# A change to a kernel

A Trainium2 kernel in raw Bass. Each change is traced through the code before it is run; then its result is given, and at the end why.

## The inputs

From the reference program:

~~~python
kernel_name = 'mk_adj_preln_d2_adj_r2_103d2d'
_drawn_inputs = setup_inputs
def setup_inputs(seed: int=0):
    np.random.seed(seed)
    _w = jnp.asarray
    def _rec_inputs():
        import jax
        import jax.numpy as jnp
        _gk = jax.random.key(seed)
        x = -0.000929 + 1 * jax.random.normal(jax.random.fold_in(_gk, 1), (4096, 128), jnp.float32)
        _w = (1.0 + jnp.arange(4096, dtype=jnp.float32)) ** (-0.5)
        _w = _w / _w.mean()
        _pij = jnp.clip(0.000976562 * _w[:, None] * _w[None, :], 0.0, 1.0)
        _a = jax.random.uniform(jax.random.fold_in(_gk, 2), (4096, 4096)) < _pij
        _a = jnp.logical_or(_a, jnp.eye(4096, dtype=bool))
        _af = _a.astype(jnp.float32)
        adj = _af
        return (x, adj)
    x, adj = _rec_inputs()
    def _L0_gnn_setup():
        import jax, jax.numpy as jnp
        import numpy as np
        N = 4096
        D = 128
        EDGE_P = 0.005
        key = jax.random.key(seed)
        kx, ka, kb = jax.random.split(key, 3)
        x = jax.random.normal(kx, (N, D), dtype=jnp.float32)
        adj = (jax.random.uniform(ka, (N, N)) < EDGE_P).astype(jnp.float32)
        adj = jnp.maximum(adj, jnp.eye(N, dtype=jnp.float32))
        beta = jax.random.uniform(kb, (1,), dtype=jnp.float32)
        return {'x': x, 'adj': adj, 'beta': beta}
    _L0_gnn_all = _L0_gnn_setup()
    _L0_gnn_in = {k: v for k, v in _L0_gnn_all.items() if k in ('beta',)}
    del _L0_gnn_all
    def _L1_gnn_setup():
        import jax, jax.numpy as jnp
        import numpy as np
        key = jax.random.key(seed)
        k1, k2, k3, k4 = jax.random.split(key, 4)
        n, in_dim, out_dim = (8192, 128, 128)
        h = jax.random.normal(k1, (n, in_dim), dtype=jnp.float32)
        adj = jax.random.uniform(k2, (n, n), dtype=jnp.float32)
        W_self = jax.random.normal(k3, (in_dim, out_dim), dtype=jnp.float32) * (1.0 / np.sqrt(in_dim))
        W_neigh = jax.random.normal(k4, (in_dim, out_dim), dtype=jnp.float32) * (1.0 / np.sqrt(in_dim))
        return {'h': h, 'adj': adj, 'W_self': W_self, 'W_neigh': W_neigh}
    _L1_gnn_all = _L1_gnn_setup()
    _L1_gnn_in = {k: v for k, v in _L1_gnn_all.items() if k in ('W_self', 'W_neigh')}
    del _L1_gnn_all
    return {'x': x, 'adj': adj, 'L0_gnn_beta': _L0_gnn_in['beta'], 'L1_gnn_W_self': _L1_gnn_in['W_self'], 'L1_gnn_W_neigh': _L1_gnn_in['W_neigh']}
def setup_inputs(seed=0):
    import zlib
    import numpy as np
    out = dict(_drawn_inputs(seed))
    spreads = {}
    factors = {}
    for name, (base, spread) in spreads.items():
        noise = np.random.default_rng([zlib.crc32(name.encode()), seed]).standard_normal(out[name].shape)
        drawn = base * np.exp(spread * noise) if base else spread * noise
        out[name] = jnp.asarray(drawn.astype(out[name].dtype))
    for name, factor in factors.items():
        out[name] = (out[name] * factor).astype(out[name].dtype)
    return out
~~~

## The kernel

This version passes the check below. Lines that stand in the diff are not repeated here, as marked.

~~~python
import concourse.bass as bass
from concourse import mybir
from contextlib import ExitStack
def gnn_program(nc, x_in, adj_in, beta_in, w_self_in, w_neigh_in, out):
    fp32, fp16, bf16, fp8 = mybir.dt.float32, mybir.dt.float16, mybir.dt.bfloat16, mybir.dt.float8e4
    u8 = mybir.dt.uint8
    ALU, ACT = mybir.AluOpType, mybir.ActivationFunctionType
    N, D = x_in.shape
    P = 128
    T = N // P
    ROWS = 512
    TPS = ROWS // P
    NS = N // ROWS
    PAIRS = T // 2
# ... lines 15 to 20 stand in the diff
    LN2 = 0.6931471805599453
    MASK = 2.0 ** 30
    EPS = 1e-5
    FP8_ONE, FP8_MINUS_ONE = 0x38, 0xB8
    TW = 2 * D + 1
    x_v = x_in.rearrange("(t p) d -> p t d", p=P)
    out_v = out.rearrange("(t p) d -> p t d", p=P)
    adj_v = adj_in.rearrange("(t p) j -> p t j", p=P)
    ctx = ExitStack()
    with ctx:
        def sb(name, shape, dt):
            return ctx.enter_context(nc.sbuf_tensor(name, shape, dt))
        def sem(name):
            return ctx.enter_context(nc.semaphore(name))
        adj_tb = sb("adj_t", [P, NS * T * ROWS], u8)
        x_sb = sb("x_sb", [P, T * D], fp32)
        table = sb("table", [P, T * TW], fp16)
        unit_t = sb("unit_t", [P, 2 * N], fp16)
        stage = sb("stage", [P, 2 * TPS * PW], fp32)
        adjm1b = sb("adjm1", [P, 2 * TPS * 2 * P], u8)
        e_hi = sb("e_hi", [P, 2 * 2 * ROWS], fp16)
        e_lo = sb("e_lo", [P, 2 * 2 * ROWS], fp16)
        acc_sb = sb("acc_sb", [P, TPS * TW], fp32)
        small = sb("small", [P, 48], fp32)
        scales2 = sb("scales2", [P, 2 * T], fp32)
        mask_id = sb("mask_id", [P, P], bf16)
        mean_h = sb("mean_h", [P, D], fp32)
        zeros_w = sb("zeros_w", [P, P], fp16)
        ps = ctx.enter_context(nc.psum_tensor("ps", [P, 8, 512], fp32))
        adj_t = adj_tb[:, :].bitcast(fp8)
        adjm1 = adjm1b[:, :].bitcast(fp8)
        room = [0]
        def early(count, dt):
            size = count * (2 if dt == fp16 else 4)
            ap = adj_t[:, room[0]:room[0] + size].bitcast(dt)
            room[0] += size
            return ap
        h_f = early(T * D, fp32)
        u_f = early(T * D, fp32)
        stats = early(T * 6, fp32)
        mv = early(T * 2, fp32)
        ident = early(P, fp32)
        ones_w = early(P, fp16)
        var_e, rstd, scale_h, bias_h, norm2, norm2_g, rnorm = [early(T, fp32) for _ in range(7)]
        neg_half = small[:, 32:40]
# ... lines 66 to 76 stand in the diff
        exp_bias = small[:, 3:4]
        b_sq = small[:, 4:5]
        b_zero = small[:, 5:6]
        b_inv = small[:, 6:7]
        b_keep = small[:, 7:8]
        b_pos = small[:, 8:9]
        no_edge = small[:, 12:16]
        den_s = small[:, 16:20]
        rden = small[:, 20:24]
        stats2 = small[:, 24:30]
# ... lines 87 to 92 stand in the diff
        acc_v = acc_sb[:, :].rearrange("p (t w) -> p t w", w=TW)
        XP = 4
        TX = T // XP
        s_x = [sem(f"x_loaded{i}") for i in range(XP)]
        s_beta = sem("beta_loaded")
        s_w = sem("weights_loaded")
        s_stage = [sem(f"stage_loaded{i}") for i in range(2)]
        s_out = sem("out_stored")
        s_ident = sem("ident_ready")
        s_first = sem("constants_ready")
        s_maskid = sem("mask_identity_ready")
        s_step = sem("dve_step")
        s_var = sem("variance_ready")
        s_rstd = sem("rstd_ready")
        s_scales = sem("scales_ready")
        s_h = sem("h_ready")
        s_norm2 = sem("norm2_ready")
        s_rnorm = sem("rnorm_ready")
        s_unit = sem("unit_ready")
        s_tp = sem("transposed")
# ... lines 113 to 119 stand in the diff
        s_ehi = sem("exp_hi_ready")
        s_exp = sem("exp_ready")
        s_elo = sem("exp_lo_ready")
        s_adjt = sem("adj_t_ready")
        s_pvhi = sem("pv_high_done")
        s_pvlo = sem("pv_low_done")
        s_evac = sem("acc_evacuated")
        s_den = sem("denominator_step")
        s_rows = sem("rows_step")
        s_pool_waited = sem("pool_waited")
        s_dve_waited = sem("dve_waited")
        s_var2 = sem("variance2_ready")
        s_pool2 = sem("pool_step2")
        s_rs2 = sem("scales2_ready")
        s_h2 = sem("h2_ready")
        s_hh2 = sem("table2_high_ready")
        s_tab2 = sem("table2_ready")
        s_ident2 = sem("ident2_ready")
# ... lines 138 to 143 stand in the diff
        s_res = sem("result_ready")
        RS = 8
        CREDIT = 2
        ONE = 1
# ... lines 148 to 158 stand in the diff
                        sp.wait_ge(s_adjm1, s * PAIRS + q * 4 + (2 * i - 4 + 2 + CREDIT_ADJ))
                        sp.dma_start(stage[:, i * TPS * PW:(i + 1) * TPS * PW].rearrange("p (t c) -> p t c", c=PW),
# ... lines 161 to 168 stand in the diff
                             x_sb[:, g * ROWS:(g + 1) * ROWS].rearrange("p (t d) -> p t d", d=D)).then_inc(s_out, 16)
            sp.wait_ge(s_out, 16 * NS)
        @block.gpsimd
        def _(pool):
            pool.memset(c_scale, HS).then_inc(s_first, 1)
            pool.memset(c_minus, -1.0).then_inc(s_first, 1)
            pool.memset(neg_half, -0.5).then_inc(s_first, 1)
            pool.memset(ident, 0.0).then_inc(s_ident, 1)
            pool.memset(ones_w, 1.0).then_inc(s_first, 1)
            pool.memset(zeros_w[:, :], 0.0).then_inc(s_first, 1)
            pool.memset(tab_v[:, :, 2 * D:TW], 1.0).then_inc(s_first, 1)
            pool.wait_ge(s_ident, 1)
            pool.affine_select(out=ident, in_=ident, compare_op=ALU.not_equal, fill=1.0, base=0,
                               pattern=[[-1, P]], channel_multiplier=1).then_inc(s_ident, 1)
            pool.wait_ge(s_first, 3)
            hv = h_f.rearrange("p (t d) -> p t d", d=D)
            def low_parts(g):
                a, b = g * TPS, (g + 1) * TPS
# ... lines 187 to 203 stand in the diff
                dst = adjm1b[:, half * TPS * 2 * P:(half + 1) * TPS * 2 * P].rearrange("p (t c) -> p t c", c=2 * P)
                pool.tensor_scalar(dst, src[:, :, half * 2 * P:(half + 1) * 2 * P], -FP8_MINUS_ONE, FP8_MINUS_ONE,
                                   ALU.mult, ALU.add).then_inc(s_adjm1, 1)
            def scales_of_x2(s):
                var, mean = var2[:, s * TPS:(s + 1) * TPS], mean2[:, s * TPS:(s + 1) * TPS]
                at = s * 3
                pool.wait_ge(s_var2, (s + 1) * TPS)
                pool.tensor_tensor(var, var, neg_half[:, 0:TPS], ALU.pow).then_inc(s_pool2, 1)
                pool.wait_ge(s_pool2, at + 1)
                pool.tensor_tensor(var, var, c_scale, ALU.mult).then_inc(s_pool2, 1)
                pool.wait_ge(s_pool2, at + 2)
                pool.tensor_tensor(mean, mean, var, ALU.mult).then_inc(s_pool2, 1)
                pool.wait_ge(s_pool2, at + 3)
                pool.tensor_tensor(mean, mean, c_minus, ALU.mult).then_inc(s_rs2, 1)
            for s in range(NS):
                with pool.Fori(0, PAIRS // UNROLL) as k:
                    for u in range(UNROLL):
                        if u % 2 == 0:
                            pool.wait_ge(s_stage[u // 2], (k + (s * (PIECES // 2) + 1)) * 16)
                        pool.wait_ge(s_scores, k * UNROLL + (s * PAIRS + u - 1 + CREDIT))
                        pool.sem_inc(s_pool_waited, 1)
                        convert(u)
                if s >= 2:
                    scales_of_x2(s - 2)
            scales_of_x2(NS - 2)
            pool.wait_ge(s_adjm1, NS * PAIRS + CREDIT_ADJ)
            pool.memset(ident2, 0.0).then_inc(s_ident2, 1)
            pool.wait_ge(s_ident2, 1)
            pool.affine_select(out=ident2, in_=ident2, compare_op=ALU.not_equal, fill=1.0, base=0,
                               pattern=[[-1, P]], channel_multiplier=1).then_inc(s_ident2, 1)
            scales_of_x2(NS - 1)
        @block.scalar
        def _(act):
            act.preload_act_table(ACT.Exp)
            def unit_high(g):
                act.wait_ge(s_tp, g + 1)
                act.activation(unit_t[:, g * ROWS:(g + 1) * ROWS], ps[:, 4 + g % 4, :], ACT.Copy).then_inc(s_uhi, 1)
            for i in range(XP):
                act.wait_ge(s_scales, i + 1)
# ... lines 243 to 258 stand in the diff
                        n = s * PAIRS + k * UNROLL + u
                        bank = 4 + 2 * (u % 2)
                        hi = e_hi[:, (u % 2) * 2 * ROWS:(u % 2 + 1) * 2 * ROWS]
                        sc = ps[:, bank:bank + 2, :].rearrange("p a b -> p (a b)")
                        act.wait_ge(s_scores, n + 1 + CREDIT)
                        act.wait_ge(s_pvhi, n - 1 + CREDIT)
                        act.wait_ge(s_adjt, n - 1 + CREDIT)
                        act.activation(hi, sc, ACT.Exp, bias=exp_bias, scale=exp_scale).then_inc(s_ehi, 1)
                        act.activation(sc, sc, ACT.Exp, bias=exp_bias, scale=exp_scale).then_inc(s_exp, 1)
            for t in range(T):
                if t % TPS == 0:
                    act.wait_ge(s_rs2, t // TPS + 1)
# ... lines 271 to 282 stand in the diff
            def then(ins):
                steps[0] += 1
                ins.then_inc(s_step, 1)
                dve.wait_ge(s_step, steps[0])
            mv_v = mv.rearrange("p (t c) -> p t c", c=2)
            def variances(i):
                dve.wait_ge(s_x[i], 16)
                for t in range(i * TX, (i + 1) * TX):
                    last = dve.bn_stats(stats[:, t * 6:(t + 1) * 6], x_sb[:, t * D:(t + 1) * D])
                then(last)
                for t in range(i * TX, (i + 1) * TX):
                    last = dve.bn_aggr(mv[:, t * 2:(t + 1) * 2], stats[:, t * 6:(t + 1) * 6])
                then(last)
                dve.tensor_scalar(var_e[:, i * TX:(i + 1) * TX], mv_v[:, i * TX:(i + 1) * TX, 1], EPS, None,
                                  ALU.add).then_inc(s_var, 1)
            def scales(i):
                part = slice(i * TX, (i + 1) * TX)
                dve.wait_ge(s_rstd, i + 1)
                then(dve.tensor_scalar(scale_h[:, part], rstd[:, part], HS, None, ALU.mult))
                dve.scalar_tensor_tensor(bias_h[:, part], mv_v[:, part, 0], -1.0, scale_h[:, part],
                                         ALU.mult, ALU.mult).then_inc(s_scales, 1)
            def norms(i):
                part = slice(i * TX, (i + 1) * TX)
                for t in range(i * TX, (i + 1) * TX):
                    dve.wait_ge(s_h, t + 1)
                    last = dve.tensor_tensor_reduce(
                        out=u_f[:, t * D:(t + 1) * D], in0=h_f[:, t * D:(t + 1) * D], in1=h_f[:, t * D:(t + 1) * D],
# ... lines 310 to 320 stand in the diff
                                  unit_t[:, g * ROWS:(g + 1) * ROWS], ALU.subtract).then_inc(s_ulo, 1)
            dve.sem_inc(s_adjm1, CREDIT_ADJ)
            dve.sem_inc(s_pvhi, CREDIT)
            dve.sem_inc(s_pvlo, CREDIT)
            dve.sem_inc(s_adjt, CREDIT)
# ... lines 326 to 335 stand in the diff
            then(dve.tensor_scalar(b_keep, b_sq, 1e-36, None, ALU.is_gt))
            then(dve.scalar_tensor_tensor(beta_s, beta, b_keep, b_zero, ALU.mult, ALU.add))
            then(dve.reciprocal(b_inv, beta_s))
            then(dve.tensor_scalar(exp_scale, beta_s, 1.0 / (HS * HS), None, ALU.mult))
            then(dve.tensor_scalar(b_pos, beta, 0.0, None, ALU.max))
# ... lines 341 to 370 stand in the diff
                ne, den, r = no_edge[:, 0:1], den_s[:, 0:1], rden[:, 0:1]
                if step == 0:
                    dve.wait_ge(s_evac, done + ONE)
                    dve.tensor_scalar(ne, acc(2 * D, 1), 0.0, None, ALU.is_equal).then_inc(s_rows, 1)
                    after(1)
                    dve.scalar_tensor_tensor(den, acc(2 * D, 1), HS, ne, ALU.mult, ALU.add).then_inc(s_rows, 1)
                    after(2)
                    dve.reciprocal(r, den).then_inc(s_rows, 1)
                if step == 1:
                    after(3)
                    dve.scalar_tensor_tensor(x_row, acc(0, D), r, x_row, ALU.mult, ALU.add).then_inc(s_rows, 1)
                if step == 2:
                    after(4)
                    dve.scalar_tensor_tensor(x_row, acc(D, D), r, x_row, ALU.mult, ALU.add).then_inc(s_rows, 1)
                    after(5)
                    dve.scalar_tensor_tensor(x_row, mean_h[:, :], ne, x_row, ALU.mult, ALU.add).then_inc(s_rows, 1)
                if step == 3:
                    after(6)
                    dve.bn_stats(stats2, x_row).then_inc(s_rows, 1)
                    after(7)
                    dve.sem_inc(s_dve_waited, 1)
                    dve.bn_aggr(mv2, stats2).then_inc(s_rows, 1)
                    after(8)
                    dve.tensor_copy(mean_dst, mv2[:, 0:1])
                    dve.tensor_scalar(var_dst, mv2[:, 1:2], EPS, None, ALU.add).then_inc(s_var2, 1)
            with dve.Fori(0, NS) as s:
                with dve.Fori(0, PAIRS // UNROLL) as k:
                    for u in range(UNROLL):
                        n = s * PAIRS + k * UNROLL + u
                        bank = 4 + 2 * (u % 2)
                        sl = slice((u % 2) * 2 * ROWS, (u % 2 + 1) * 2 * ROWS)
                        dve.wait_ge(s_ehi, n + 1)
                        dve.tensor_scalar(adj_tb[:, bass.ds(s * T * ROWS + k * UNROLL * 2 * ROWS + u * 2 * ROWS, 2 * ROWS)],
                                          e_hi[:, sl], 0.0, FP8_ONE, ALU.is_gt, ALU.mult).then_inc(s_adjt, 1)
                        dve.wait_ge(s_exp, n + 1)
                        dve.wait_ge(s_pvlo, n - 1 + CREDIT)
                        dve.tensor_tensor(e_lo[:, sl], ps[:, bank:bank + 2, :].rearrange("p a b -> p (a b)"),
                                          e_hi[:, sl], ALU.subtract).then_inc(s_elo, 1)
                        with dve.If(s > 0):
                            prev = nc.s_assert_within(s - 1, 0, NS - 2,
                                skip_runtime_bounds_check_because="the branch is taken from the second supertile on")
                            finish_rows(u, s, x_sb[:, bass.ds(prev * ROWS + k * D, D)],
                                        lambda at, size: acc_sb[:, bass.ds(k * TW + at, size)],
# ... lines 414 to 419 stand in the diff
                a, b = g * TPS, (g + 1) * TPS
                dve.wait_ge(s_h2, (g + 1) * TPS)
                dve.tensor_copy(tab_v[:, a:b, D:2 * D], h2_v[:, a:b, :]).then_inc(s_hh2, 1)
# ... lines 423 to 442 stand in the diff
                                             ALU.mult)
                then(last)
# ... lines 445 to 453 stand in the diff
            for g in range(NS):
                pe.wait_ge(s_unit, (g + 1) * TPS)
                if g >= 4:
                    pe.wait_ge(s_ulo, g - 3)
                for t in range(TPS):
                    at = (g * TPS + t) * D
                    last = pe.transpose(ps[:, 4 + g % 4, t * P:(t + 1) * P], u_f[:, at:at + D], ident)
                last.then_inc(s_tp, 1)
            pe.wait_ge(s_ulo, NS)
            pe.wait_ge(s_maskid, 1)
            def scores(s, pair, par, n):
                pe.wait_ge(s_elo, n - 1 + CREDIT)
                pe.wait_ge(s_adjm1, n + 1 + CREDIT_ADJ)
                for c in range(2):
                    dst = ps[:, 4 + 2 * par + c, :]
                    ch = pair * (2 * P) + c * P
                    hi_j, lo_j = unit_t[:, bass.ds(ch, P)], unit_t[:, bass.ds(N + ch, P)]
                    hi_i, lo_i = unit_t[:, bass.ds(s * ROWS, ROWS)], unit_t[:, bass.ds(N + s * ROWS, ROWS)]
                    pe.matmul(dst, lo_j, hi_i, start=True, stop=False)
                    pe.matmul(dst, hi_j, lo_i, start=False, stop=False)
                    pe.matmul(dst, hi_j, hi_i, start=False, stop=False)
                    for t in range(TPS):
                        at = (par * TPS + t) * 2 * P + c * P
                        last = pe.matmul(dst[:, t * P:(t + 1) * P], adjm1[:, at:at + P], mask_id[:, :],
                                         start=False, stop=(t == TPS - 1))
                last.then_inc(s_scores, 1)
            def attend(part, pair, par, n, end=False):
                high = part is e_hi
                lo = 0 if high else D
                if high:
                    pe.wait_ge(s_ehi, n + 1)
                else:
                    pe.wait_ge(s_elo, n + 1 + CREDIT)
                for c in range(2):
                    mov = table[:, bass.ds((pair * 2 + c) * TW + lo, TW - lo)]
                    for t in range(TPS):
                        at = par * 2 * ROWS + c * ROWS + t * P
                        last = pe.matmul(ps[:, t, lo:TW], part[:, at:at + P], mov, start=False, stop=end and c == 1)
# ... lines 492 to 501 stand in the diff
                        n = s * PAIRS + k * UNROLL + u
                        if not (end and u == UNROLL - 1):
                            scores(s, k * UNROLL + (u + 1), (u + 1) % 2, n + 1)
                        else:
                            with pe.If(s < NS - 1):
                                scores(nc.s_assert_within(s + 1, 1, NS - 1, skip_runtime_bounds_check_because=
                                    "the branch is not taken in the last supertile"), 0, 0, n + 1)
                        if first and u == 0:
                            pe.wait_ge(s_evac, s + ONE)
                            for t in range(TPS):
                                pe.matmul(ps[:, t, 0:TW], zeros_w[:, :], tab(0), start=True, stop=False)
                        attend(e_hi, k * UNROLL + u, u % 2, n)
# ... lines 514 to 537 stand in the diff
                if g >= 2:
                    pe.wait_ge(s_res, g - 1)
                for b in range(T):
                    if g == 0 and b % TPS == 0:
                        pe.wait_ge(s_tab2, b // TPS + 1)
                    for t in range(TPS):
                        at = (g * T + b) * ROWS + t * P
                        last = pe.matmul(ps[:, 4 * (g % 2) + t, 0:TW], adj_t[:, at:at + P], tab(b),
                                         start=(b == 0), stop=(b == T - 1))
# ... lines 547 to 559 stand in the diff
    import concourse.bacc as _bacc
    from concourse import mybir as _mybir
    from concourse.bass_utils import run_bass_kernel_spmd as _run
    nc = _bacc.Bacc("TRN2", target_bir_lowering=False, num_devices=1)
    arrays, args = {}, []
    for name in _INS:
        a = _np.ascontiguousarray(inputs[name])
        arrays[f"in_{name}_dram"] = a
        args.append(nc.dram_tensor(f"in_{name}_dram", a.shape, _mybir.dt.from_np(a.dtype), kind="ExternalInput").ap())
    shape = inputs["x"].shape
    args.append(nc.dram_tensor("out_0_dram", shape, _mybir.dt.float32, kind="ExternalOutput").ap())
    gnn_program(nc, *args)
    r = _run(nc, [arrays], core_ids=[0])
    return r.results[0]["out_0_dram"]
~~~

## The check

Each version is built for the chip and then run in the instruction-level simulator with its race detector on. The run must end, and the outputs must be finite and agree with the reference within bounds. A version can fail by a data race, a semaphore race, a deadlock, NaN or inf, wrong values, a read of memory that it has not written, or a refusal by the build. The simulator fills memory that was never written with NaN and refuses most reads of bytes that still belong to an earlier tile.

## Change 1, to the kernel above

~~~diff
--- before.py
+++ after.py
@@ -15,6 +15,7 @@
     PIECES = PAIRS // 2
     PW = 4 * P
     UNROLL = 4
+    WS = 1024.0
     HS = 256.0
     CREDIT_ADJ = 3
     E_BITS = 14
@@ -66,11 +67,18 @@
         c_scale = small[:, 40:44]
         c_minus = small[:, 44:48]
         h2_f = unit_t[:, :].bitcast(fp32)
-        w_cat = stage[:, 0:2 * D]
-        ident2 = stage[:, 256:384]
-        neigh = stage[:, 512:1024]
-        neigh_t = stage[:, 1024:1536]
-        h2_t = stage[:, 1536:2048]
+        room2 = [0]
+        def late(count, dt):
+            size = count * (2 if dt == fp16 else 4) // 4
+            ap = stage[:, room2[0]:room2[0] + size]
+            room2[0] += size
+            return ap if dt == fp32 else ap.bitcast(dt)
+        w_in = late(2 * D, fp32)
+        w_hi, w_lo = late(2 * D, fp16), late(2 * D, fp16)
+        ident2 = late(P, fp16)
+        neigh = late(ROWS, fp32)
+        neigh_p = late(2 * ROWS, fp16)
+        parts_t = late(4 * ROWS, fp16)
         beta = small[:, 0:1]
         beta_s = small[:, 1:2]
         exp_scale = small[:, 2:3]
@@ -87,6 +95,8 @@
         mv2 = small[:, 30:32]
         mean2 = scales2[:, 0:T]
         var2 = scales2[:, T:2 * T]
+        def post_bank(g):
+            return 4 * (g % 2) if g < NS - 1 else 4 * ((g + 1) % 2)
         def tab(t, lo=0, hi=TW):
             return table[:, t * TW + lo:t * TW + hi]
         tab_v = table[:, :].rearrange("p (t w) -> p t w", w=TW)
@@ -113,7 +123,8 @@
         s_uhi = sem("unit_hi_ready")
         s_ulo = sem("unit_lo_ready")
         s_hh = sem("table_high_ready")
-        s_tab = sem("table_ready")
+        s_tab = sem("table_low_by_gpsimd")
+        s_tab_v = sem("table_low_by_vector")
         s_cs = sem("colsum_ready")
         s_adjm1 = sem("adjm1_ready")
         s_scores = sem("scores_ready")
@@ -138,6 +149,7 @@
         s_agg = sem("agg_ready")
         s_aggden = sem("agg_step")
         s_neigh = sem("neigh_ready")
+        s_wsplit = sem("weights_split")
         s_post_t = sem("post_transposed")
         s_post_c = sem("post_copied")
         s_post_m = sem("post_multiplied")
@@ -148,11 +160,10 @@
         block = ctx.enter_context(nc.Block())
         @block.sync
         def _(sp):
+            sp.dma_start(beta, beta_in.partition_broadcast(P)).then_inc(s_beta, 16)
             for i in range(XP):
                 sp.dma_start(x_sb[:, i * TX * D:(i + 1) * TX * D].rearrange("p (t d) -> p t d", d=D),
                              x_v[:, TX * i:TX * (i + 1), :]).then_inc(s_x[i], 16)
-                if i == 0:
-                    sp.dma_start(beta, beta_in.partition_broadcast(P)).then_inc(s_beta, 16)
             with sp.Fori(0, NS) as s:
                 with sp.Fori(0, PIECES // 2) as q:
                     for i in range(2):
@@ -161,8 +172,8 @@
                                      adj_v[:, bass.ds(s * TPS, TPS), bass.ds(q * 2 * PW + i * PW, PW)]
                                      ).then_inc(s_stage[i], 16)
             sp.wait_ge(s_adjm1, NS * PAIRS + CREDIT_ADJ)
-            sp.dma_start(w_cat[:, 0:D], w_neigh_in).then_inc(s_w, 16)
-            sp.dma_start(w_cat[:, D:2 * D], w_self_in).then_inc(s_w, 16)
+            sp.dma_start(w_in[:, 0:D], w_neigh_in).then_inc(s_w, 16)
+            sp.dma_start(w_in[:, D:2 * D], w_self_in).then_inc(s_w, 16)
             for g in range(NS):
                 sp.wait_ge(s_res, g + 1)
                 sp.dma_start(out_v[:, g * TPS:(g + 1) * TPS, :],
@@ -187,17 +198,26 @@
                 pool.wait_ge(s_hh, g + 1)
                 pool.tensor_tensor(tab_v[:, a:b, 0:D], hv[:, a:b, :], tab_v[:, a:b, D:2 * D], ALU.subtract
                                    ).then_inc(s_tab, 1)
-            for i in range(XP + 1):
+            def units(i):
+                for t in range(i * TX, (i + 1) * TX):
+                    pool.tensor_scalar(u_f[:, t * D:(t + 1) * D], h_f[:, t * D:(t + 1) * D], rnorm[:, t:t + 1], HS,
+                                       ALU.mult, ALU.mult).then_inc(s_unit, 1)
+            def inverse_roots(i):
                 if i < XP:
                     part = slice(i * TX, (i + 1) * TX)
                     pool.wait_ge(s_var, i + 1)
                     pool.tensor_tensor(rstd[:, part], var_e[:, part], neg_half, ALU.pow).then_inc(s_rstd, 1)
-                if i >= 1:
-                    part = slice((i - 1) * TX, i * TX)
-                    pool.wait_ge(s_norm2, i)
+                if i >= 2:
+                    part = slice((i - 2) * TX, (i - 1) * TX)
+                    pool.wait_ge(s_norm2, i - 1)
                     pool.tensor_tensor(rnorm[:, part], norm2_g[:, part], neg_half, ALU.pow).then_inc(s_rnorm, 1)
-            for g in range(NS):
-                low_parts(g)
+                    pool.wait_ge(s_rnorm, i - 1)
+                    units(i - 2)
+            for i in range(XP + 2):
+                inverse_roots(i)
+                if i >= 3:
+                    low_parts(2 * i - 6)
+                    low_parts(2 * i - 5)
             def convert(u):
                 slot, half = u // 2, u % 2
                 src = stage[:, slot * TPS * PW:(slot + 1) * TPS * PW].rearrange("p (t c) -> p t c", c=PW)
@@ -243,16 +263,11 @@
                 for t in range(i * TX, (i + 1) * TX):
                     act.activation(h_f[:, t * D:(t + 1) * D], x_sb[:, t * D:(t + 1) * D], ACT.Relu,
                                    bias=bias_h[:, t:t + 1], scale=scale_h[:, t:t + 1]).then_inc(s_h, 1)
-                    if t % TPS == TPS - 1:
-                        a, b = t - TPS + 1, t + 1
-                        act.wait_ge(s_h, t + 1)
-                        act.activation(tab_v[:, a:b, D:2 * D], h_f.rearrange("p (t d) -> p t d", d=D)[:, a:b, :],
-                                       ACT.Copy).then_inc(s_hh, 1)
-                if i >= 1:
-                    unit_high(2 * i - 2)
-                    unit_high(2 * i - 1)
-            unit_high(NS - 2)
-            unit_high(NS - 1)
+                if i == 3:
+                    unit_high(0)
+                    unit_high(1)
+            for g in range(2, NS):
+                unit_high(g)
             with act.Fori(0, NS) as s:
                 with act.Fori(0, PAIRS // UNROLL) as k:
                     for u in range(UNROLL):
@@ -271,12 +286,13 @@
                 act.activation(h2_f[:, t * D:(t + 1) * D], x_sb[:, t * D:(t + 1) * D], ACT.Relu,
                                bias=mean2[:, t:t + 1], scale=var2[:, t:t + 1]).then_inc(s_h2, 1)
             for g in range(NS):
-                b0 = 4 * (g % 2)
-                act.wait_ge(s_post_t, g + 1)
+                b0 = post_bank(g)
                 if g >= 1:
                     act.wait_ge(s_post_m, g)
-                act.activation(neigh_t, ps[:, b0, :], ACT.Copy).then_inc(s_post_c, 1)
-                act.activation(h2_t, ps[:, b0 + 1, :], ACT.Copy, scale=1.0 / HS).then_inc(s_post_c, 1)
+                for i in range(2):
+                    act.wait_ge(s_post_t, 2 * g + i + 1)
+                    act.activation(parts_t[:, i * 2 * ROWS:(i + 1) * 2 * ROWS], ps[:, b0 + i, :].bitcast(fp16), ACT.Copy
+                                   ).then_inc(s_post_c, 1)
         @block.vector
         def _(dve):
             steps = [0]
@@ -310,11 +326,9 @@
                         scale=1.0, scalar=0.0, op0=ALU.mult, op1=ALU.add, accum_out=norm2[:, t:t + 1])
                 then(last)
                 dve.tensor_scalar(norm2_g[:, part], norm2[:, part], 1e-20, None, ALU.max).then_inc(s_norm2, 1)
-            def units(i):
-                dve.wait_ge(s_rnorm, i + 1)
-                for t in range(i * TX, (i + 1) * TX):
-                    dve.tensor_scalar(u_f[:, t * D:(t + 1) * D], h_f[:, t * D:(t + 1) * D], rnorm[:, t:t + 1], HS,
-                                      ALU.mult, ALU.mult).then_inc(s_unit, 1)
+            def table_high(g):
+                dve.tensor_copy(tab_v[:, g * TPS:(g + 1) * TPS, D:2 * D],
+                                h_f.rearrange("p (t d) -> p t d", d=D)[:, g * TPS:(g + 1) * TPS, :]).then_inc(s_hh, 1)
             def unit_low(g):
                 dve.wait_ge(s_uhi, g + 1)
                 dve.tensor_tensor(unit_t[:, N + g * ROWS:N + (g + 1) * ROWS], ps[:, 4 + g % 4, :],
@@ -326,10 +340,6 @@
             dve.sem_inc(s_elo, CREDIT)
             dve.sem_inc(s_scores, CREDIT)
             dve.sem_inc(s_rows, TPS * RS)
-            variances(0)
-            scales(0)
-            variances(1)
-            scales(1)
             dve.wait_ge(s_beta, 16)
             then(dve.tensor_tensor(b_sq, beta, beta, ALU.mult))
             then(dve.tensor_scalar(b_zero, b_sq, 1e-36, 1e-18, ALU.is_le, ALU.mult))
@@ -341,30 +351,38 @@
             then(dve.tensor_scalar(exp_bias, b_pos, -1.0, E_BITS * LN2, ALU.mult, ALU.add))
             dve.wait_ge(s_ident, 2)
             dve.tensor_scalar(mask_id[:, :], ident, b_inv, MASK * HS * HS, ALU.mult, ALU.mult).then_inc(s_maskid, 1)
+            variances(0)
+            variances(1)
+            scales(0)
+            variances(2)
+            scales(1)
             norms(0)
-            variances(2)
+            table_high(0)
+            table_high(1)
+            variances(3)
             scales(2)
-            units(0)
             norms(1)
-            variances(3)
+            table_high(2)
+            table_high(3)
             scales(3)
-            units(1)
+            norms(2)
+            table_high(4)
+            table_high(5)
             unit_low(0)
             unit_low(1)
-            norms(2)
-            unit_low(2)
-            unit_low(3)
-            units(2)
             norms(3)
-            unit_low(4)
-            unit_low(5)
-            units(3)
-            unit_low(6)
-            unit_low(7)
-            dve.wait_ge(s_cs, 1)
-            then(dve.tensor_scalar(mean_h[:, :], ps[:, 0, 0:D], 1.0 / (HS * N), None, ALU.mult))
-            dve.scalar_tensor_tensor(mean_h[:, :], ps[:, 0, D:2 * D], 1.0 / (HS * N), mean_h[:, :],
-                                     ALU.mult, ALU.add).then_inc(s_evac, ONE)
+            table_high(6)
+            table_high(7)
+            for g in range(2, NS - 2):
+                unit_low(g)
+            for g in range(NS - 2, NS):
+                dve.wait_ge(s_hh, g + 1)
+                dve.tensor_tensor(tab_v[:, g * TPS:(g + 1) * TPS, 0:D],
+                                  h_f.rearrange("p (t d) -> p t d", d=D)[:, g * TPS:(g + 1) * TPS, :],
+                                  tab_v[:, g * TPS:(g + 1) * TPS, D:2 * D], ALU.subtract).then_inc(s_tab_v, 1)
+            unit_low(NS - 2)
+            unit_low(NS - 1)
+            dve.sem_inc(s_evac, ONE)
             def finish_rows(step, done, x_row, acc, at, mean_dst, var_dst):
                 def after(i):
                     dve.wait_ge(s_rows, at + i)
@@ -414,6 +432,10 @@
                                         (s * TPS + k) * RS, mean2[:, bass.ds(prev * TPS + k, 1)],
                                         var2[:, bass.ds(prev * TPS + k, 1)])
                 dve.wait_ge(s_pvlo, s * PAIRS + (PAIRS + CREDIT))
+                dve.sem_inc(s_dve_waited, 1)
+                with dve.If(s < 1):
+                    dve.wait_ge(s_cs, 1)
+                    dve.tensor_scalar(mean_h[:, :], ps[:, 0, 3 * D:4 * D], 1.0 / (HS * N), None, ALU.mult)
                 dve.tensor_copy(acc_v, ps[:, 0:TPS, 0:TW]).then_inc(s_evac, 1)
             h2_v = h2_f.rearrange("p (t d) -> p t d", d=D)
             def second_table(g):
@@ -423,20 +445,47 @@
                 dve.wait_ge(s_hh2, g + 1)
                 dve.tensor_tensor(tab_v[:, a:b, 0:D], h2_v[:, a:b, :], tab_v[:, a:b, D:2 * D], ALU.subtract
                                   ).then_inc(s_tab2, 1)
+            last_rows = [x_sb[:, (T - TPS + t) * D:(T - TPS + t + 1) * D] for t in range(TPS)]
             second_table(0)
+            dve.wait_ge(s_evac, NS + ONE)
+            then(dve.tensor_scalar(no_edge, acc_v[:, :, 2 * D], 0.0, None, ALU.is_equal))
+            then(dve.scalar_tensor_tensor(den_s, acc_v[:, :, 2 * D], HS, no_edge, ALU.mult, ALU.add))
+            then(dve.reciprocal(rden, den_s))
             for t in range(TPS):
-                for u in range(UNROLL):
-                    tn = T - TPS + t
-                    finish_rows(u, NS, x_sb[:, tn * D:(tn + 1) * D],
-                                lambda at, size: acc_sb[:, t * TW + at:t * TW + at + size],
-                                (NS * TPS + t) * RS, mean2[:, tn:tn + 1], var2[:, tn:tn + 1])
-            for g in range(1, NS):
+                last = dve.scalar_tensor_tensor(last_rows[t], acc_v[:, t, 0:D], rden[:, t:t + 1], last_rows[t],
+                                                ALU.mult, ALU.add)
+            then(last)
+            second_table(1)
+            for t in range(TPS):
+                last = dve.scalar_tensor_tensor(last_rows[t], acc_v[:, t, D:2 * D], rden[:, t:t + 1], last_rows[t],
+                                                ALU.mult, ALU.add)
+            then(last)
+            second_table(2)
+            for t in range(TPS):
+                last = dve.scalar_tensor_tensor(last_rows[t], mean_h[:, :], no_edge[:, t:t + 1], last_rows[t],
+                                                ALU.mult, ALU.add)
+            then(last)
+            last_st = acc_sb[:, 0:TPS * 6]
+            last_mv = acc_sb[:, TPS * 6:TPS * 8].rearrange("p (t c) -> p t c", c=2)
+            for t in range(TPS):
+                last = dve.bn_stats(last_st[:, t * 6:(t + 1) * 6], last_rows[t])
+            then(last)
+            for t in range(TPS):
+                last = dve.bn_aggr(last_mv[:, t, :], last_st[:, t * 6:(t + 1) * 6])
+            then(last)
+            then(dve.tensor_copy(mean2[:, T - TPS:T], last_mv[:, :, 0]))
+            dve.tensor_scalar(var2[:, T - TPS:T], last_mv[:, :, 1], EPS, None, ALU.add).then_inc(s_var2, TPS)
+            for g in range(3, NS - 1):
                 second_table(g)
+            dve.wait_ge(s_w, 32)
+            then(dve.tensor_scalar(w_hi, w_in, WS, None, ALU.mult))
+            dve.scalar_tensor_tensor(w_lo, w_in, WS, w_hi, ALU.mult, ALU.subtract).then_inc(s_wsplit, 1)
+            second_table(NS - 1)
             xg = x_sb[:, :].rearrange("p (g r) -> p g r", r=ROWS)
             for g in range(NS):
                 b0 = 4 * (g % 2)
                 dve.wait_ge(s_agg, g + 1)
-                then(dve.tensor_scalar(den_s, ps[:, b0:b0 + 4, 2 * D], 1.0, HS, ALU.max, ALU.mult))
+                then(dve.tensor_scalar(den_s, ps[:, b0:b0 + 4, 2 * D], 1.0, None, ALU.max))
                 then(dve.reciprocal(rden, den_s))
                 for t in range(TPS):
                     last = dve.tensor_scalar(neigh[:, t * D:(t + 1) * D], ps[:, b0 + t, 0:D], rden[:, t:t + 1], None,
@@ -445,9 +494,13 @@
                 for t in range(TPS):
                     last = dve.scalar_tensor_tensor(neigh[:, t * D:(t + 1) * D], ps[:, b0 + t, D:2 * D],
                                                     rden[:, t:t + 1], neigh[:, t * D:(t + 1) * D], ALU.mult, ALU.add)
-                last.then_inc(s_neigh, 1)
+                then(last)
+                then(dve.tensor_copy(neigh_p[:, 0:ROWS], neigh))
+                dve.tensor_tensor(neigh_p[:, ROWS:2 * ROWS], neigh, neigh_p[:, 0:ROWS], ALU.subtract
+                                  ).then_inc(s_neigh, 1)
                 dve.wait_ge(s_post_m, g + 1)
-                dve.tensor_tensor(xg[:, g, :], ps[:, b0 + 2, :], xg[:, g, :], ALU.add).then_inc(s_res, 1)
+                dve.scalar_tensor_tensor(xg[:, g, :], ps[:, post_bank(g) + 2, :], 1.0 / (HS * WS), xg[:, g, :],
+                                         ALU.mult, ALU.add).then_inc(s_res, 1)
         @block.tensor
         def _(pe):
             pe.wait_ge(s_ident, 2)
@@ -492,10 +545,8 @@
                 last.then_inc(s_pvhi if high else s_pvlo, 1)
             scores(0, 0, 0, 0)
             pe.wait_ge(s_first, 6)
-            pe.wait_ge(s_tab, NS)
-            for t in range(T):
-                last = pe.matmul(ps[:, 0, 0:TW], ones_w, tab(t), start=(t == 0), stop=(t == T - 1))
-            last.then_inc(s_cs, 1)
+            pe.wait_ge(s_tab, NS - 2)
+            pe.wait_ge(s_tab_v, 2)
             with pe.Fori(0, NS) as s:
                 def body(k, first, end):
                     for u in range(UNROLL):
@@ -514,24 +565,44 @@
                         if not (first and u == 0):
                             attend(e_lo, k * UNROLL + (u - 1), (u - 1) % 2, n - 1)
                     if end:
+                        with pe.If(s < 1):
+                            for t in range(T):
+                                for lo in (0, D):
+                                    last = pe.matmul(ps[:, 0, 3 * D:4 * D], ones_w[:, :], tab(t, lo, lo + D),
+                                                     start=False, stop=False, skip_group_check=True)
+                            last.then_inc(s_cs, 1)
                         attend(e_lo, PAIRS - 1, (PAIRS - 1) % 2, n, end=True)
                 body(0, True, False)
                 with pe.Fori(1, PAIRS // UNROLL - 1) as k:
                     body(k, False, False)
                 body(PAIRS // UNROLL - 1, False, True)
-            def post_transpose(g):
-                pe.wait_ge(s_neigh, g + 1)
-                for src, bank in ((neigh, 0), (h2_f[:, g * ROWS:(g + 1) * ROWS], 1)):
+            def post_transpose(g, which):
+                if which == 1:
+                    pe.wait_ge(s_neigh, g + 1)
+                elif g == NS - 1:
+                    pe.wait_ge(s_res, NS - 1)
+                dst = ps[:, post_bank(g) + which, :].bitcast(fp16)
+                for part in range(2):
                     for t in range(TPS):
-                        last = pe.transpose(ps[:, 4 * (g % 2) + bank, t * P:(t + 1) * P], src[:, t * D:(t + 1) * D], ident2)
+                        if which == 1:
+                            src = neigh_p[:, part * ROWS + t * D:part * ROWS + (t + 1) * D]
+                        else:
+                            src = tab(g * TPS + t, D - part * D, 2 * D - part * D)
+                        at = part * ROWS + t * P
+                        last = pe.transpose(dst[:, at:at + P], src, ident2)
                 last.then_inc(s_post_t, 1)
-            def post_multiply(g):
-                pe.wait_ge(s_post_c, 2 * g + 2)
+            def post_multiply(g, which):
+                pe.wait_ge(s_post_c, 2 * g + which + 1)
+                w = slice(D - which * D, 2 * D - which * D)
                 for t in range(TPS):
-                    dst = ps[:, 4 * (g % 2) + 2, t * P:(t + 1) * P]
-                    pe.matmul(dst, neigh_t[:, t * P:(t + 1) * P], w_cat[:, 0:D], start=True, stop=False)
-                    last = pe.matmul(dst, h2_t[:, t * P:(t + 1) * P], w_cat[:, D:2 * D], start=False, stop=True)
-                last.then_inc(s_post_m, 1)
+                    at = which * 2 * ROWS + t * P
+                    high, low = parts_t[:, at:at + P], parts_t[:, at + ROWS:at + ROWS + P]
+                    for i, (a, b) in enumerate(((low, w_hi), (high, w_lo), (high, w_hi))):
+                        last = pe.matmul(ps[:, post_bank(g) + 2, t * P:(t + 1) * P], a, b[:, w],
+                                         start=(which == 0 and t == 0 and i == 0), stop=(which == 1 and i == 2),
+                                         skip_group_check=True)
+                if which == 1:
+                    last.then_inc(s_post_m, 1)
             pe.wait_ge(s_evac, NS + ONE)
             pe.wait_ge(s_adjt, NS * PAIRS + CREDIT)
             for g in range(NS):
@@ -547,13 +618,19 @@
                     if g >= 1 and b == T // 4:
                         if g == 1:
                             pe.wait_ge(s_ident2, 2)
-                            pe.wait_ge(s_w, 32)
-                        post_transpose(g - 1)
+                            pe.wait_ge(s_wsplit, 1)
+                        post_transpose(g - 1, 0)
+                        post_transpose(g - 1, 1)
                     if g >= 1 and b == T // 2:
-                        post_multiply(g - 1)
+                        post_multiply(g - 1, 0)
+                        post_multiply(g - 1, 1)
+                    if g == NS - 1 and b == T * 3 // 4:
+                        post_transpose(g, 0)
+                    if g == NS - 1 and b == T - 2:
+                        post_multiply(g, 0)
                 last.then_inc(s_agg, 1)
-            post_transpose(NS - 1)
-            post_multiply(NS - 1)
+            post_transpose(NS - 1, 1)
+            post_multiply(NS - 1, 1)
 _INS = ["x", "adj", "L0_gnn_beta", "L1_gnn_W_self", "L1_gnn_W_neigh"]
 def kernel(**inputs):
     import numpy as _np
~~~

### Trace

1. Hunks in diff order.
- `WS = 1024.0`: new weight scale.
- `late()`: recarves `stage` into `w_in`, `w_hi`, `w_lo`, `ident2`, `neigh`, `neigh_p`, `parts_t`.
- `post_bank(g)`: new bank index.
- `s_tab` is joined by `s_tab_v`; `s_wsplit` is new.
- SP: the beta load goes first; weights go to `w_in`.
- GpSimd: `units` moves here, with a new `inverse_roots` order; `low_parts` covers g = 0..5.
- ACT: the table copy is removed, `unit_high` is delayed, and the post copies become fp16 in two steps.
- DVE: `table_high` added, prologue reordered, low parts for g = 6, 7, `mean_h` in an `If`, batched last rows, weight split, `neigh_p`, scaled residual.
- PE: column sum moves into bank 0 columns 384:512 at the end of supertile 0; post transposes and multiplies split by `which`.

2. Space in `stage`: it holds 2*4*512 = 4096 fp32 columns. `late` takes 256 + 128 + 128 + 64 + 512 + 512 + 1024 = 2624, so it fits. `w_in` is loaded after `sp.wait_ge(s_adjm1, NS * PAIRS + CREDIT_ADJ)`, when every convert has read `stage`. `ident2` has the same wait on GpSimd. `w_hi` follows `dve.wait_ge(s_w, 32)`, the full count of two DMAs. No old reader remains.

3. Can the prologue deadlock? GpSimd trip 2 waits for s_var 3 and then s_norm2 1. DVE runs variances 0, 1, scales 0, variances 2, scales 1, norms 0, so both arrive. Trip 3 needs s_var 4 and s_norm2 2. DVE reaches `variances(3)`, then `scales(2)` on s_rstd 3, which trip 2 gave, then `norms(1)`. Its `scales(3)` needs s_rstd 4, given at the start of trip 3. ACT finishes all four parts before `unit_high(0)`, so `norms(3)` gets s_h 32. PE at g = 4 needs s_ulo 1, which `unit_low(0)` supplies before `norms(3)`. No cycle appears.

4. Are `u_f` and `rnorm` ordered? DVE writes `u_f` as the reduce output, then raises s_norm2; GpSimd waits on `s_norm2, i - 1`, then on `s_rnorm, i - 1` before `units(i - 2)`. `table_high(0)` and `(1)` read tiles 0..7 after `norms(0)` waited for s_h 8. `low_parts` runs at i = 3, 4, 5 with g = 0..5, giving s_tab 6 = NS - 2; DVE gives s_tab_v 2. PE waits for both. These close.

5. Does the moved column sum read live `ones_w`? In `adj_t`, `h_f` takes 0..16384, `u_f` up to 32768, stats 768, mv 256 and ident 512, so `ones_w` is at 34304..34560. Supertile 0 writes 0..16384 and supertile 1 up to 32768. Supertile 2 is the first to reach it, after the column sum. The first adjacency write over `h_f` needs s_ehi 1, hence s_scores, hence a convert that GpSimd issues after its `units` and `low_parts`; each Q7 core works in order. `ones_w` holds.

6. Are bank 0 columns 384:512 valid? The zero matmul has `start=True`; the Trainium skill's PSUM page says that this clears the bits of the whole 2 KiB bank. The first column-sum matmul therefore overwrites and the other 63 add. DVE reads after `s_pvlo` and `s_cs`, and PE's next write to that bank waits on s_evac. `mean_h` precedes the `tensor_copy` whose completion raises s_evac, and `finish_rows` waits on that. This closes.

7. Last rows: `last_st` and `last_mv` use `acc_sb` 0:32 after `then(last)` on its readers. The s_var2 increment of TPS brings the total to 32, which GpSimd awaits. `second_table(1)` and `(2)` need only earlier scales. No fault.

8. Are the post operands legal? Eight fp16 transposes of 128 columns fill 2048 bytes, one bank, in unit step and even runs. ACT reads fp16 from PSUM, which the PSUM page allows. `post_multiply` clears bank +2 once, and the remaining column slices find clear bits. DVE waits for s_post_m before rewriting `neigh_p`; ACT waits for s_post_m before rewriting `parts_t`. Fine.

9. What orders `post_transpose(g, 0)` against DVE's reads of the aggregate? Aggregation of g = 0 writes banks 0..3. After `dve.wait_ge(s_agg, 1)` DVE reads `ps[:, b0:b0 + 4, 2 * D]`, then `ps[:, b0 + t, 0:D]` and `ps[:, b0 + t, D:2 * D]`, bank 0 among them. Only after that comes `.then_inc(s_neigh, 1)`.

On PE, g = 1 aggregates into banks 4..7 and at b = 8 calls `post_transpose(0, 0)`. Its destination is `post_bank(0) + 0` = bank 0, all 2048 bytes. The wait is chosen by `if which == 1: pe.wait_ge(s_neigh, g + 1)`, `elif g == NS - 1: pe.wait_ge(s_res, NS - 1)`. With which = 0 and g = 0, neither runs.

10. Does another wait cover it? At g = 1 PE waits for s_ident2 2 and s_wsplit 1. DVE raises s_wsplit before `second_table(NS - 1)`, ahead of the whole aggregate loop, so it says nothing of these reads. `if g >= 2: pe.wait_ge(s_res, g - 1)` is skipped at g = 1. The s_tab2 waits also precede the reads. The s_neigh wait comes in the following call, `post_transpose(0, 1)`, after the writes to bank 0 were issued. The PE loop is printed in full here.

11. Middle trip, g = 4: `post_transpose(3, 0)` writes bank 4, which held aggregate 3. PE has s_res >= 3, covering groups 0..2 only; DVE's reads of group 3 end at s_neigh 4. Still unordered. Last trip: `post_transpose(6, 0)` at g = 7 writes bank 0 with s_res >= 6, again one short. For g = 7 itself, post_bank is 0, the aggregate is in 4..7, and the s_res 7 wait suffices. So groups 0..6 are exposed.

12. Could time separate them? PE runs 36 matmuls first, while DVE runs about ten short instructions, so the values may survive. That is duration, not order. The PSUM page asks for bank and quadrant to be guarded by semaphore, and TensorE writing beside a VectorE read there is a collision.

13. Weighing: the prologue, column sum, space and scaling close. The unguarded write of the self transposes into bank b0, against DVE's reads of the aggregate there, has no ordering on any schedule. The old form waited on s_neigh before both transposes; the split left it on one. A race report is forecast at the first post transpose, on PSUM bank 0.

Verdict before the run: it fails with a data race (chance of passing: 4 in 100).

### Result

The version failed with a data race.

~~~text
PsumBankConflict: PSUM bank conflict (core 0): PE WRITE(ps) and the earlier DVE READ(ps) both use PSUM bank 0, partitions 0-31, and nothing orders them: the earlier instruction is DVE instruction #766 and engine PE is only synchronized with DVE instructions through #759.
Prior Instruction I-1272 : DVE TensorScalarPtr wait:S[dve_step]>=37 out=[dt.float32@stage_set+576:[[4096, 128], [1, 128]]] in=[dt.float32@ps_set+128:[[4096, 128], [1, 128]], dt.float32@small_set+20:[[48, 128], [1, 1]], dt.float32@stage_set+576:[[4096, 128], [1, 128]]] op0=AluOpType.mult reverse0=False op1=AluOpType.add reverse1=False apply_transpose=False is_tensor_scalar_addr=False is_scalar_tensor_tensor=True is_tensor_tensor_scan=False negate_second_output=False 
Current Instruction I-2471 :  PE Matmult wait:S[weights_split]>=1 out=[dt.float16@ps_set:[[8192, 128], [1, 128]]] in=[dt.float16@stage_set+1024:[[8192, 128], [1, 128]], dt.float16@table_set+128:[[8224, 128], [1, 128]]] start_tensor_calc=True stop_tensor_calc=True is_transpose=True tile_size=(128, 128) tile_position=(0, 0) 
~~~

## Trying a fix

Steps 9 to 11 found it. I-2471 writes fp16 bank 0 from `table_set+128`, so it is `post_transpose(0, 0)`; DVE #766 reads `ps_set+128`, the t = 0 high half. PE knows DVE only through #759. Groups 0 to 6 need `s_neigh`; group 7 must keep its `s_res` wait.

~~~diff
--- before.py
+++ after.py
@@ -578,5 +578,5 @@
                 body(PAIRS // UNROLL - 1, False, True)
             def post_transpose(g, which):
-                if which == 1:
+                if which == 1 or g < NS - 1:
                     pe.wait_ge(s_neigh, g + 1)
                 elif g == NS - 1:
~~~

`s_neigh` rises on the last DVE instruction after every aggregate read of the group, so the first transpose of groups 0 to 6 now follows them. Aggregate g - 1 has raised `s_agg` before PE waits, so no cycle forms. Group 7 keeps `s_res` 7, since `s_neigh` 8 would need its unfinished aggregate. No count or space changes. The remaining risk is a fault in the split post multiplies or in their fp16 values, which the first run never reached. Chance of passing: 90 in 100.

The patched version passed the check.

The pass confirms that the missing `s_neigh` wait was the only fault the check finds; the patched version was not run on a chip. The patch cures it. It gives up overlap of the self transposes of groups 0 to 6 with DVE's work on `neigh_p`, since `s_neigh` rises after the low half, later than the last PSUM read. The same wait placed before `post_transpose(g - 1, 0)` in the aggregate loop would give the same order and would not win that overlap back.

## Why change 1 failed

The rule comes from the Trainium skill's PSUM page: engines must be kept apart per bank and quadrant by semaphore. Before the change, one `s_neigh` wait stood ahead of both transposes, and so after DVE's last read of the aggregate. A chip would be exposed: overlap raises `PSUM_COLLISION` with wrong reads, and the eight transposes can also overwrite the aggregate in that bank before DVE has read it. Chip timing: not run.

The trace in hindsight. Steps 9, 10 and 11 hold and decided it: they found the missing wait, ruled out the other semaphores, and named groups 0 to 6, the groups to which the patch adds the wait.

Recounted: `late` takes 2624 of 4096 columns; `ones_w` lies at 34304..34560; s_var2 reaches 28 + 4 = 32; nine trips of b give 36 matmuls before the call; DVE's ten instructions are 1 + 1 + 4 + 4.

The patched version keeps the prologue, column sum and weight split that steps 2 to 8 closed, and the check found no fault there; the trace named no second fault.

To carry over. When one call that writes several PSUM banks is split into separate calls, check that some wait ahead of each call covers the last access to its bank by another engine; a wait left on the later call does not protect the earlier one.
